# A change to a kernel

A Trainium2 kernel in raw Bass. Each change is traced through the code before it is run; then its result is given, and at the end why.

## The inputs

From the reference program:

~~~python
kernel_name = 'mk_conv_preact_d4_conv_nchw128_r2_cf0417'
~~~

The reference program's inputs, by name, type and shape:

~~~text
x: float32 [4, 64, 128, 128]
L0_conv_gn_w: float32 [64]
L0_conv_gn_b: float32 [64]
L0_conv_w1: float32 [64, 64]
L0_conv_b1: float32 [64]
L0_conv_w2: float32 [64, 64]
L0_conv_b2: float32 [64]
L1_conv_w_d: float32 [64, 64, 9]
L1_conv_b_d: float32 [64]
L1_conv_w_u: float32 [64, 64, 9]
L1_conv_b_u: float32 [64]
L1_conv_w_r: float32 [64, 64, 9]
L1_conv_b_r: float32 [64]
L1_conv_w_l: float32 [64, 64, 9]
L1_conv_b_l: float32 [64]
L2_conv_kernel_td: float32 [64, 1, 9, 64]
L2_conv_kernel_dt: float32 [64, 1, 9, 64]
L2_conv_kernel_lr: float32 [64, 1, 9, 64]
L2_conv_kernel_rl: float32 [64, 1, 9, 64]
L3_conv_qkv_w: float32 [192, 64]
L3_conv_qkv_b: float32 [192]
L3_conv_o1_w: float32 [64, 64]
L3_conv_o1_b: float32 [64]
L3_conv_o2_w: float32 [64, 64]
L3_conv_o2_b: float32 [64]
L3_conv_kln_w: float32 [8, 1, 8]
L3_conv_kln_b: float32 [8, 1, 8]
L3_conv_vln_w: float32 [8, 1, 8]
L3_conv_vln_b: float32 [8, 1, 8]
~~~

## The kernel

This version passes the check below. Parts that the changes do not touch are left out, as marked.

~~~python
import math
import numpy as np
import concourse.bass as bass
from concourse import mybir
from contextlib import ExitStack
def build_program(nc, D, out):
    F32, F32R = mybir.dt.float32, mybir.dt.float32r
    ALU, ACT, AX = mybir.AluOpType, mybir.ActivationFunctionType, mybir.AxisListType
    B, C, H, W = 4, 64, 128, 128
    P = 2 * C
    HALF = W // 2
    ROW = B * HALF
    PAIRS = H // 2
    TAPS2 = 5
    PADDED = HALF + 4
    EDGE = 2
    TAP_ORDER = (2, 1, 3, 0, 4)
    CR = 8
    CHUNKS = H // CR
    NT = CR * HALF
    WH = HALF // 2
    RING_ROWS = 64
    LATE_W = WH // 2
    STRIPE_ROWS = 16
    STREAMS = 2 * H // STRIPE_ROWS
    QUADS, LAST_QUADS = 32, 2
    UNITS = QUADS
    ADDS = B * (QUADS - LAST_QUADS) + 2 * LAST_QUADS
    LATE_ADDS = 2 * LAST_QUADS
    WARM_STATS, WARM_BLOCK, WARM_SWEEP, WARM_TURN = 4, 5, 4, 16
    SUMMED = (2, 3)
    EPS = 1e-5
    HEADS, HD = 8, 8
    HU = HD - 1
    KVN = 2 * HEADS * HU
    PARTS = NT // P
    KV_COLS = PARTS * KVN
    GROUPS = 2 * PARTS * 2 * HEADS
    KV_TILES = B * CHUNKS
    KV_BANKS, KV_SLOTS = 3, 4
    GRAM_LAG, SCALE_LAG = 4, 2
    N_PIX = H * W
    sweeps = []
    for layer in (0, 1):
        sweeps += [(layer, "H", False), (layer, "H", True), (layer, "W", False), (layer, "W", True)]
    NS = len(sweeps)
    ctx = ExitStack()
    with ctx:
        def sb(name, shape, dt=F32):
            return ctx.enter_context(nc.sbuf_tensor(name, shape, dt))
        def sem(name):
            return ctx.enter_context(nc.semaphore(name))
# ... lines 53 to 66 left out
        gmats = sb("gmats", [P, 2, P])
        vecs = sb("vecs", [P, 6])
        stats = sb("stats", [P, B, CHUNKS, 6])
        quad_bn = stats[:].rearrange("p b j s -> p (b j) s").rearrange("p (b z) s -> p b z s", b=2)
        sums = sb("sums", [P, 2, B, UNITS])
        first_tile = sb("first_tile", [P, 2, 2])
        minus_shift = sb("minus_shift", [P, B])
        mv = sb("mv", [P, B, 2])
        gn_mean = sb("gn_mean", [P, B])
        gn_var = sb("gn_var", [P, B])
        gn_a = sb("gn_a", [P, B])
        gn_c = sb("gn_c", [P, B])
        gn_t = sb("gn_t", [P, 4, B])
        a1 = sb("a1", [P, B])
        cb = sb("cb", [P, B])
        aff = sb("aff", [P, 2, B])
        eps_t = sb("eps_t", [P, 1])
        ffn1_w = sb("ffn1_w", [P, P])
        ffn2_w = sb("ffn2_w", [P, 2, P])
        ffn1_s = sb("ffn1_s", [P, B, P])
        ffn1_b = sb("ffn1_b", [P, B])
        ring = [0, res[:].rearrange("p r b w -> p (r b w)")]
        def in_ring(n):
            ring[0] += n
            assert ring[0] <= RING_ROWS * B * WH
            return ring[1][:, ring[0] - n:ring[0]]
# ... lines 93 to 122 left out
        BANK = 512
        pair = [ctx.enter_context(nc.psum_tensor(f"banks{2 * i}_{2 * i + 1}", [P, 2 * BANK], F32)) for i in range(4)]
        bank = [pair[i // 2][:, (i % 2) * BANK:(i % 2 + 1) * BANK] for i in range(8)]
        resid = D["resid"]
        x_loaded = [sem(f"x_loaded{j}") for j in range(CHUNKS)]
        consts_loaded = sem("consts_loaded")
        memory_set = sem("memory_set")
        small_operand_ready = sem("small_operand_ready")
        small_product_done = sem("small_product_done")
        variance_ready = sem("variance_ready")
        root_ready = sem("root_ready")
        dve_link = sem("dve_link")
        coefs_ready = sem("coefs_ready")
        ffn_up_done = sem("ffn_up_done")
        hidden_ready = sem("hidden_ready")
        x_scaled = sem("x_scaled")
        x_scaled_by_pool = sem("x_scaled_by_pool")
        ffn_down_done = sem("ffn_down_done")
        ffn_added = sem("ffn_added")
# ... lines 142 to 185 left out
        STEPS = H - 1
        def quad_at(z):
            if z < 16:
                return 1, slice(z * 8, z * 8 + 8), slice(0, WH)
            if z < 24:
                return 0, slice((z - 16) * 16, (z - 15) * 16), slice(16, 32)
            if z < 28:
                return 0, slice((z - 24) * 32, (z - 23) * 32), slice(8, 16)
            lo = 4 if z < 30 else 0
            return 0, slice(z % 2 * 64, z % 2 * 64 + 64), slice(lo, lo + 4)
        def quad_cells(z, b):
            g, rows_, ws = quad_at(z)
            return state[:, rows_, g, b, ws]
        def quad_residual(z, b):
            g, rows_, ws = quad_at(z)
            if z >= 24:
                return late_res[:, rows_, b, ws]
            at = rows_.start % STRIPE_ROWS
            return stripes[quad_stream(z) % 2][:, at:at + rows_.stop - rows_.start, b, ws]
        def quad_stream(z):
            return z // 2 if z < 16 else z - 8
        def steps_before(z):
            return STEPS if z >= 30 else (64, 96, 112, 120)[(z >= 16) + (z >= 24) + (z >= 28)] - 1
        def added_through(layer, z, b):
            return ADDS * layer + (B * z + b + 1 if z < QUADS - LAST_QUADS else B * (QUADS - LAST_QUADS) + 2 * (z - QUADS + LAST_QUADS) + b - 1)
        def due_after(z):
            return 2 * z + (3 if z < 16 else 4)
        def hbase(n):
            return sum(STEPS + (0 if rev else 1) for _, _, rev in sweeps[:n])
        def row_count(n):
            return STEPS * n
        def row_of(rev, i, k):
            return (H - 1 - k) - 2 * i if rev else 2 * i + k
        def tile_of(j, b):
            return half_rows[:, bass.ts(j, 2 * CR), b, :]
        def by_halves(ap):
            return ap.rearrange("p b (g w) -> p g b w", g=2)
        def cells(n, images, i, k, g):
            _, along, rev = sweeps[n]
            if along == "H":
                return state[:, row_of(rev, i, k), :, images, :]
            s = (1 - k) if rev else k
            w = (HALF - 1 - g * WH) - i if rev else i - g * WH if g else i
            return state_b[:, :, s, g, images, w].rearrange("p h b -> p b h")
        def half_of(q, b):
            at = (q + b) % 2
            return slice(at * C, (at + 1) * C)
        def halves(n, i):
            return 1 - i // WH if sweeps[n][2] else i // WH
        def as_cells(n, ap):
            return by_halves(ap) if sweeps[n][1] == "H" else ap
        def slot(n, k):
            return (k + 1) % 2 if sweeps[n][2] else k
        @block.sync
        def _(sp):
# ... lines 241 to 243 left out
            def load_taps(n):
                if n >= 2:
                    sp.wait_ge(conv_done[1], STEPS * (n - 1))
                for q in range(2):
                    for r in range(2):
                        taps = [(s, 2 * s + q - r) for s in range(TAPS2) if 0 <= 2 * s + q - r <= 8]
                        s0, t0, cnt = taps[0][0], taps[0][1], len(taps)
                        sp.dma_start(w_taps[q * C:(q + 1) * C, n % 2, s0:s0 + cnt, r * C:(r + 1) * C],
                                      D["taps"][n, :, t0:t0 + 2 * cnt - 1:2, :]).then_inc(taps_loaded[n % 2], 16)
            sp.wait_ge(memory_set, 19)
            load_taps(0)
            def store_residual_a(j):
                for q in range(2):
                    for r in range(2):
                        src = state[q * C:(q + 1) * C, :, :, :, :].rearrange(
                            "c (j hp r) g b w -> c j hp r (g b w)", r=2, hp=CR // 2)[:, j, :, r, :]
                        dst = resid.rearrange("(j hp) (r c) s n -> j r c s hp n", hp=CR // 2, r=2)[j, r, :, q, :, :]
                        sp.dma_start(dst, src).then_inc(resid_stored, 16)
            with sp.Fori(0, CHUNKS) as j:
                sp.wait_ge(ffn_added, j * B + B)
                store_residual_a(j)
            load_taps(1)
            for layer in (0, 1):
# ... lines 267 to 270 left out
                def turn(m, k):
                    hp = m * -2 + (PAIRS - 1 - k)
                    for s in range(2):
                        for q in range(2):
                            sp.dma_start(state_b[q * C:(q + 1) * C, hp, s, :, :, :],
                                         turn_ring[s * C:(s + 1) * C, k, q, :, :, :]).then_inc(pair_turned[k], 16)
# ... lines 277 to 294 left out
                def load_stripe(q):
                    if q >= 2:
                        sp.wait_ge(resid_added, added_through(layer, 2 * (q - 2) + 1 if q < 10 else q + 6, B - 1))
                    at, g = q % (H // STRIPE_ROWS) * STRIPE_ROWS, 0 if q >= H // STRIPE_ROWS else 1
                    for s in range(2):
                        sp.dma_start(stripes[q % 2].rearrange("p (hp s) b w -> p hp s (b w)", s=2)[:, :, s, :],
                                     resid.rearrange("hp p s n -> p hp s n")
                                     [:, at // 2:(at + STRIPE_ROWS) // 2, s, g * B * WH:(g + 1) * B * WH]).then_inc(stripe_loaded[q % 2], 16)
                def store_half(hp, g, done):
                    for s in range(2):
                        sp.dma_start(resid.rearrange("hp p s n -> p hp s n")[:, hp, s, g * B * WH:(g + 1) * B * WH],
                                     state_b[:, hp, s, g, :, :].rearrange("p hp b w -> p hp (b w)")).then_inc(done, 16)
                def store_upper(q):
                    sp.wait_ge(resid_added, added_through(layer, 2 * q + 1, B - 1))
                    hp = slice(q * STRIPE_ROWS // 2, (q + 1) * STRIPE_ROWS // 2)
                    store_half(hp, 1, upper_stored)
                def cross(hp, g, done):
                    for q in range(2):
                        sp.dma_start(state_b[q * C:(q + 1) * C, hp, 1 - q, g, :, :].rearrange("c hp b w -> c hp (b w)"),
                                     resid.rearrange("hp (r c) s n -> r c hp s n", r=2)
                                     [1 - q, :, hp, q, g * B * WH:(g + 1) * B * WH]).then_inc(done, 16)
# ... lines 316 to 361 left out
        def _(pool):
            nc.gpsimd.memset(eps_t[:], EPS).then_inc(memory_set, 1)
            nc.gpsimd.memset(w_taps[:], 0.0).then_inc(memory_set, 1)
            nc.gpsimd.memset(ffn1_w[:], 0.0).then_inc(memory_set, 1)
            nc.gpsimd.memset(ffn2_w[:], 0.0).then_inc(memory_set, 1)
            for c in range(2):
# ... lines 368 to 380 left out
            def pool_done(ins):
                pool_steps[0] += 1
                ins.then_inc(pool_link, 1)
                pool.wait_ge(pool_link, pool_steps[0])
            def helmert_basis():
                pool.wait_ge(block3_consts_loaded, 16 * 14)
                pool_done(nc.gpsimd.tensor_copy(prefix[:, :, :, 1], plain[:, :, :, 0]))
                for k in range(2, HD):
                    pool_done(nc.gpsimd.tensor_tensor(prefix[:, :, :, k], prefix[:, :, :, k - 1], plain[:, :, :, k - 1], ALU.add))
                for k in range(1, HD):
                    u = helmert[:, :, :, k - 1]
                    norm = 1.0 / math.sqrt(k * (k + 1))
                    pool_done(nc.gpsimd.tensor_scalar(u, plain[:, :, :, k], -k * norm, None, ALU.mult))
                    pool_done(nc.gpsimd.tensor_scalar(prefix[:, :, :, k], prefix[:, :, :, k], norm, None, ALU.mult))
                    last = nc.gpsimd.tensor_tensor(u, u, prefix[:, :, :, k], ALU.add)
                last.then_inc(basis_ready, 1)
            def tails(n):
                slot_ = n % KV_SLOTS
                pool.wait_ge(deviation_ready, n + 1)
                if n >= KV_SLOTS:
                    pool.wait_ge(gram_done, n - KV_SLOTS + 1)
                tail = gram_kv[:, slot_, :, :, :, HU]
                nc.gpsimd.tensor_scalar(tail, sdev[:, slot_, :].rearrange("p (u v h) -> p u v h", v=2, h=HEADS),
                                        EPS, None, ALU.add).then_inc(tails_ready, 1)
                pool.wait_ge(tails_ready, n + 1)
                nc.gpsimd.tensor_tensor(dprod[:, slot_, :].rearrange("p (u h) -> p u h", h=HEADS),
                                        tail[:, :, 0, :], tail[:, :, 1, :], ALU.mult).then_inc(scale_product_ready, 1)
            def scale_x(layer):
                base = B * CHUNKS * layer
                pool.wait_ge(coefs_ready, 5 if layer else 1)
                for j in range(CHUNKS):
                    for b in range(layer, B):
                        pool.wait_ge(ffn_up_done, base + j * B + b + 1)
                        xs = half_rows[:, j * 2 * CR:(j + 1) * 2 * CR, b, :]
                        nc.gpsimd.tensor_scalar(xs, xs, a1[:, b:b + 1], cb[:, b:b + 1], ALU.mult,
                                                ALU.add).then_inc(x_scaled_by_pool, 1)
            scale_x(0)
            def scale_first_row(layer):
                pool.wait_ge(coefs_ready, 2 + layer)
                for c in range(2):
                    pool.wait_ge(row_ready[c], hbase(4 * layer) + 1)
                for b in range(B):
                    xs = state[:, 0, :, b, :]
                    nc.gpsimd.tensor_scalar(xs, xs, gn_a[:, b:b + 1], gn_c[:, b:b + 1], ALU.mult, ALU.add).then_inc(first_row_scaled, 1)
            def add_residual(layer):
                for z in range(QUADS):
                    for c in range(2):
                        pool.wait_ge(row_stored[c], STEPS * (4 * layer + 3) + steps_before(z))
                    if z < 24:
                        q = quad_stream(z)
                        pool.wait_ge(stripe_loaded[q % 2], 32 * (STREAMS // 2 * layer + q // 2 + 1))
                    else:
                        pool.wait_ge(late_loaded, 16 * 16 * (layer + 1))
                    for b in range(0 if z < QUADS - LAST_QUADS else 2, B):
                        nc.gpsimd.tensor_tensor(quad_cells(z, b), quad_cells(z, b), quad_residual(z, b), ALU.add).then_inc(resid_added, 1)
# ... lines 436 to 444 left out
        def _(act):
            act.wait_ge(memory_set, 19)
            for dst, src in ((gmats[:], D["gmats"].rearrange("g p q -> p g q")), (vecs[:], D["vecs"]), (sweep_bias[:], D["sbias"])):
                act.dma_start(dst, src).then_inc(consts_loaded, 16)
            for q in range(2):
                blk = slice(q * C, (q + 1) * C)
                act.dma_start(ffn1_w[blk, blk], D["w1t"]).then_inc(consts_loaded, 16)
                act.dma_start(ffn2_w[blk, 0, blk], D["w2t"]).then_inc(consts_loaded, 16)
                act.dma_start(ffn2_w[blk, 1, blk], D["o2t"]).then_inc(consts_loaded, 16)
                act.dma_start(plain[blk, 0, :, :].rearrange("c g e -> c (g e)"), D["kvt"]).then_inc(block3_consts_loaded, 16)
                act.dma_start(o1_dup[:, q, :], D["o1t"]).then_inc(block3_consts_loaded, 16)
                act.dma_start(o1_t[blk, :], D["o1t"]).then_inc(block3_consts_loaded, 16)
            for dst, src in ((bq[:], D["bq"]), (ln_cols[:], D["ln_cols"]), (ln_tail[:], D["ln_pat"][:, 1, :]), (gmask[:], D["gmask"]),
                             (wq[:], D["wq"]), (wq_t[:], D["wqt"]),
                             (plain[0:C, 1, :, :].rearrange("c g e -> c (g e)"), D["ln_pat"][:, 0, :]),
                             (plain[0:1, 2, :, :].rearrange("c g e -> c (g e)"), D["kvb"])):
                act.dma_start(dst, src).then_inc(block3_consts_loaded, 16)
            def root(k):
                act.wait_ge(variance_ready, k)
                nc.scalar.activation(gn_t[:, 1, :], gn_var[:], ACT.Sqrt, bias=eps_t[:]).then_inc(root_ready, 1)
            root(1)
            root(2)
            def ffn(layer, func):
                base = B * CHUNKS * layer
                act.wait_ge(coefs_ready, 5 if layer else 1)
                def tile(j, b):
                    t = j * B + (b + base)
                    act.wait_ge(ffn_up_done, t + 1)
                    nc.scalar.activation(hid[:, b, :], bank[b], func, bias=ffn1_b[:, b:b + 1]).then_inc(hidden_ready, 1)
                def scale(j):
                    xs = tile_of(j, 0)
                    nc.scalar.activation(xs, xs, ACT.Identity, scale=a1[:, 0:1], bias=cb[:, 0:1]).then_inc(x_scaled, 1)
                def square(j, b):
                    act.wait_ge(ffn_added, j * B + b + 1)
                    act.wait_ge(shift_ready, 1)
                    if not isinstance(j, int) or j > 1:
                        act.wait_ge(ffn_squares_summed, j * 2 + (b - 5))
                    nc.scalar.activation(sq[:, b - 2, 0:NT].rearrange("p (r w) -> p r w", w=WH), tile_of(j, b), ACT.Square,
                                         bias=minus_shift[:, b:b + 1], accum_out=sums[:, 1, b, bass.ds(j, 1)]
                                         ).then_inc(ffn_squares_summed, 1)
                def chunk(j, squares):
                    tile(j, 0)
                    tile(j, 1)
                    if layer:
                        scale(j)
                    if squares:
                        square(j + -1, 2)
                    tile(j, 2)
                    if squares:
                        square(j + -1, 3)
                    tile(j, 3)
                chunk(0, False)
                if layer == 0:
                    chunk(1, False)
                    chunk(2, True)
                with act.Fori(1 if layer else 3, CHUNKS) as j:
                    chunk(j, layer == 0)
                if layer == 0:
                    for b in (2, 3):
                        square(CHUNKS - 1, b)
            ffn(0, ACT.Relu)
            def rows(n):
                layer, along, rev = sweeps[n]
                first, start = n % 4 == 0, row_count(n)
                if first:
                    root(3 + layer)
                    act.wait_ge(coefs_ready, 2 + layer)
                    if layer == 0:
                        act.wait_ge(resid_stored, 16 * 4 * CHUNKS)
                    else:
                        act.wait_ge(upper_crossed, 32 * H // STRIPE_ROWS)
                        act.wait_ge(first_crossed, 32)
                if n % 4 == 2:
                    for k in range(2):
                        act.wait_ge(pair_turned[k], 64 * (PAIRS // 2) * (layer + 1))
# ... lines 520 to 522 left out
                def row(i, k, g):
                    if first:
                        for b in range(B):
                            src = state[:, row_of(rev, i, k), :, b, :]
                            last = nc.scalar.activation(biased_row[:, k, b, :].rearrange("p (g w) -> p g w", g=2), src,
                                                        ACT.Identity, scale=gn_a[:, b:b + 1], bias=aff[:, 0, b:b + 1])
                        last.then_inc(biased_row_ready, 1)
                        return
                    nc.scalar.activation(as_cells(n, biased_row[:, k, :, :]), cells(n, slice(0, B), i, k, g), ACT.Identity,
                                         bias=sweep_bias[:, n:n + 1]).then_inc(biased_row_ready, 1)
                if first:
                    for b in range(B):
# ... lines 535 to 545 left out
                def next_row(i, k, g=0):
                    for c in range(2):
                        act.wait_ge(row_ready[c], i * 2 + (hbase(n) + k - 2 + (0 if rev else 1)))
                        if not isinstance(i, int) or STEPS * n + k:
                            act.wait_ge(row_stored[c], i * 2 + (STEPS * n + k - 2))
                    row(i, k, g)
# ... lines 552 to 575 left out
            def quad_sum(layer, z, b):
                at = 2 * QUADS * layer + 2 * z + b - 2
                act.wait_ge(resid_added, added_through(layer, z, b))
                if at >= 4:
                    act.wait_ge(quad_summed, at - 3)
                    act.wait_ge(squares_summed, at - 3 - (2 if z == 1 else 0))
                src = quad_cells(z, b)
                nc.scalar.activation(bank[2 + b][:, z % 2 * 256:z % 2 * 256 + 256].rearrange("p (r w) -> p r w", w=src.shape[-1]),
                                     src, ACT.Identity, accum_out=sums[:, 0, b, z:z + 1]).then_inc(quad_summed, 1)
            def quad_square(layer, z, b):
                at = 2 * QUADS * layer + 2 * z + b - 2
                if at >= 4:
                    act.wait_ge(squares_summed, at - 3)
                act.wait_ge(shift_ready, layer + 2)
                src = quad_cells(z, b)
                nc.scalar.activation(bank[4 + b][:, z % 2 * 256:z % 2 * 256 + 256].rearrange("p (r w) -> p r w", w=src.shape[-1]),
                                     src, ACT.Square, bias=minus_shift[:, b:b + 1],
                                     accum_out=sums[:, 1, b, z:z + 1]).then_inc(squares_summed, 1)
            def quad_moments(layer, z, b):
                quad_sum(layer, z, b)
                if z == 1 and b == 3:
                    for z0 in range(2):
                        quad_square(layer, z0, 2)
                        quad_square(layer, z0, 3)
                elif z > 1:
                    quad_square(layer, z, b)
            def last_quads(layer):
                for z in range(QUADS - LAST_QUADS, QUADS):
                    for b in (2, 3):
                        quad_moments(layer, z, b)
            for n in range(4):
                rows(n)
            last_quads(0)
            for n in range(4, 8):
                rows(n)
            last_quads(1)
            root(5)
            act.wait_ge(bias_products_done, 1)
            nc.scalar.activation(bias_rows[:].rearrange("p b n -> p (b n)"), bank[4][:, 0:B * KVN], ACT.Copy).then_inc(bias_rounded, 1)
            def kv_banks(n):
                return pair[n % KV_BANKS][:].rearrange("p (q n) -> p q n", q=2)[:, :, 0:KV_COLS]
            def kv_square(n):
                act.wait_ge(kv_done, n + 1)
                if n >= 2:
                    act.wait_ge(group_sums_ready, n - 1)
                nc.scalar.activation(sq[:, n % 2, :].rearrange("p (q n) -> p q n", q=2), kv_banks(n), ACT.Square).then_inc(kv_squared, 1)
            def kv_root(n):
                act.wait_ge(group_sums_ready, n + 1)
                if n >= KV_SLOTS:
                    act.wait_ge(tails_ready, n - KV_SLOTS + 1)
                nc.scalar.activation(sdev[:, n % KV_SLOTS, :], ssum[:, n % KV_SLOTS, :], ACT.Sqrt, scale=1.0 / HU).then_inc(deviation_ready, 1)
            def kv_copy(n):
                if n >= KV_SLOTS:
                    act.wait_ge(gram_done, n - KV_SLOTS + 1)
                nc.scalar.activation(gram_kv[:, n % KV_SLOTS, :, :, :, 0:HU].rearrange("p (q t) v h e -> p q (t v h) e", q=2),
                                     kv_banks(n).rearrange("p q (g e) -> p q g e", e=HU), ACT.Copy).then_inc(kv_copied, 1)
# ... lines 632 to 634 left out
                    kv_root(n - 1)
                kv_copy(n)
            kv_root(KV_TILES - 1)
            act.wait_ge(gram_done, KV_TILES)
            nc.scalar.activation(gram_one.rearrange("p b n -> p (b n)")[:, 0:B * C], bank[6][:, 0:B * C], ACT.Copy).then_inc(gram_copied, 1)
            ffn(1, ACT.Gelu)
        @block.tensor
        def _(pe):
            steps = [0]
            def stat_product(g, cols):
                steps[0] += 1
                pe.wait_ge(small_operand_ready, steps[0])
                nc.tensor.matmul(bank[7][:, 0:cols.shape[-1]], gmats[:, g, :], cols, start=True, stop=True).then_inc(small_product_done, 1)
            def keep_warm(products):
                for _ in range(products):
                    nc.tensor.matmul(bank[5][:, 0:P], gmats[:, 0, :], ones[:].bitcast(F32), start=True, stop=True)
            pe.wait_ge(consts_loaded, 16 * 9)
            stat_product(0, mv[:, :, 0])
            stat_product(0, gn_t[:, 3, :])
            stat_product(1, gn_t[:, 2, :])
            keep_warm(WARM_STATS)
            steps[0] += 1
            pe.wait_ge(small_operand_ready, steps[0])
            nc.tensor.matmul(bank[7][:, 0:B], ffn1_w[:], aff[:, 1, :], start=True, stop=True).then_inc(small_product_done, 1)
            keep_warm(WARM_BLOCK)
            def ffn(layer):
                base = B * CHUNKS * layer
                pe.wait_ge(coefs_ready, 5 if layer else 1)
                def up(j, b):
                    for q in range(2):
                        src, dst = slice(q * C, (q + 1) * C), half_of(q, b)
                        last = nc.tensor.matmul(bank[b][dst], ffn1_s[src, b, src],
                                                half_rows[src, j * 2 * CR:(j + 1) * 2 * CR, b, :], start=True, stop=True)
                    last.then_inc(ffn_up_done, 1)
                def down(j, b):
                    pe.wait_ge(hidden_ready, base + j * B + b + 1)
                    if j:
                        pe.wait_ge(ffn_added, base + (j - 1) * B + b + 1)
                    for q in range(2):
                        src, dst = half_of(q, b), slice(q * C, (q + 1) * C)
                        last = nc.tensor.matmul(bank[B + b][dst], ffn2_w[src, layer, src], hid[src, b, :], start=True, stop=True)
                    last.then_inc(ffn_down_done, 1)
                for j in range(CHUNKS):
                    for first in (0, 2):
                        up(j, first)
                        up(j, first + 1)
                        if first:
                            down(j, 0)
                            down(j, 1)
                        elif j:
                            down(j - 1, 2)
                            down(j - 1, 3)
                down(CHUNKS - 1, 2)
                down(CHUNKS - 1, 3)
            ffn(0)
            def conv(n, c, k, hcount):
                par, src = slot(n, k), slot(n, 1 - k)
                out_ps = bank[2 * c + par][:, 0:2 * HALF].rearrange("p (b w) -> p b w", b=2)
                pe.wait_ge(row_ready[c], hcount)
                for at, s in enumerate(TAP_ORDER):
                    lo, hi = max(0, EDGE - s), min(HALF, HALF + EDGE - s)
                    for q in range(2):
                        blk = slice(q * C, (q + 1) * C)
                        last = nc.tensor.matmul(out_ps[blk, :, lo:hi], w_taps[:, n % 2, s, blk], x_row[c][src][:, :, s + lo:s + hi],
                                                start=at == 0, stop=at == TAPS2 - 1)
                last.then_inc(conv_done[c], 1)
            def sweep(n):
                rev = sweeps[n][2]
                before = hbase(n) + (0 if rev else 1)
                pe.wait_ge(taps_loaded[n % 2], 64 * (n // 2 + 1))
                for c in range(2):
                    conv(n, c, 1, before)
                with pe.Fori(1, PAIRS) as i:
                    for k in range(2):
                        for c in range(2):
                            conv(n, c, k, i * 2 + (before + k - 1))
            for n in range(NS):
                if n % 4 == 0:
                    stat_product(0, mv[:, :, 0])
                    stat_product(0, gn_t[:, 3, :])
                    keep_warm(WARM_SWEEP)
                sweep(n)
                if n % 4 == 1:
                    keep_warm(WARM_TURN)
            stat_product(0, mv[:, :, 0])
            stat_product(0, gn_t[:, 3, :])
            def operands():
                steps[0] += 1
                pe.wait_ge(small_operand_ready, steps[0])
            pe.wait_ge(weights_folded, 1)
            pe.wait_ge(basis_ready, 1)
            for b in range(B):
                at = bank[4][:, b * KVN:(b + 1) * KVN].rearrange("p (g e) -> p g e", e=HU)
                nc.tensor.matmul(at, gnc_cols[:, b, :], helmert[0:C, 0, :, 0:HU], start=True, stop=False)
                last = nc.tensor.matmul(at, ones[0:C, :].bitcast(F32), helmert[0:C, 2, :, 0:HU], start=False, stop=True)
            last.then_inc(bias_products_done, 1)
            nc.tensor.matmul(bank[7][0:C, 0:B], wq_t[:], gn_c[0:C, :], start=True, stop=True).then_inc(small_product_done, 1)
            keep_warm(WARM_BLOCK)
            def kv_products(n):
                b, j = n % B, n // B
                if n >= KV_BANKS:
                    pe.wait_ge(kv_copied, n - KV_BANKS + 1)
                for q in range(2):
                    blk = slice(q * C, (q + 1) * C)
# ... lines 739 to 751 left out
            def gram(n):
                b, slot_ = n % B, n % KV_SLOTS
                pe.wait_ge(v_scaled, n + 1)
                for t in range(PARTS):
                    for q in range(2):
# ... lines 757 to 763 left out
                last.then_inc(gram_done, 1)
            pe.wait_ge(bias_ready, 1)
            for n in range(KV_TILES):
                if n == KV_BANKS - 1:
                    operands()
                    nc.tensor.matmul(bank[6][:, 0:C], uv[:, 0, :], wq[:], start=True, stop=True)
                    nc.tensor.matmul(bank[6][:, C:2 * C], uv[:, 1, :], o1_t[0:C, :], start=True, stop=True)
                    nc.tensor.matmul(bank[6][:, 2 * C:2 * C + B], uv[:, 0, :], q_col[:], start=True, stop=True).then_inc(small_product_done, 1)
                kv_products(n)
                if n >= GRAM_LAG:
# ... lines 774 to 778 left out
            for b in range(B):
                at = b // 2 * BANK + b % 2 * (P + 1)
                last = nc.tensor.matmul(pair[0][:, at:at + P + 1], gram_sb[:, b, :], q_ext[:, b, :], start=True, stop=True)
            last.then_inc(small_product_done, 1)
            operands()
            for b in range(B):
                nc.tensor.matmul(bank[2][:, b * C:(b + 1) * C], r_sb[:, b, 0:P], v_o1[:, 0, :], start=True, stop=True)
            nc.tensor.matmul(bank[3][:, 0:B], v_o1[:].rearrange("p r n -> p (r n)"), r_sb[:, :, P], start=False,
                             stop=True).then_inc(small_product_done, 1)
            keep_warm(WARM_BLOCK)
            ffn(1)
        @block.vector
        def _(dve):
            chain = [0]
            def link(ins):
                chain[0] += 1
                ins.then_inc(dve_link, 1)
                dve.wait_ge(dve_link, chain[0])
            gp, gq, rt = [0], [0], [0]
            def to_pe(ins):
                ins.then_inc(small_operand_ready, 1)
                gq[0] += 1
                dve.wait_ge(small_product_done, gq[0])
            def rsqrt(dst, var):
                nc.vector.tensor_copy(gn_var[:], var).then_inc(variance_ready, 1)
                rt[0] += 1
                dve.wait_ge(root_ready, rt[0])
                link(nc.vector.reciprocal(dst, gn_t[:, 1, :]))
            def from_bn_stats():
                for b in range(B):
                    ins = nc.vector.bn_aggr(mv[:, b, :], stats[:, b, :, :].rearrange("p j s -> p (j s)"))
                to_pe(ins)
            def group_norm():
                link(nc.vector.tensor_copy(gn_mean[:], bank[7][:, 0:B]))
                link(nc.vector.tensor_tensor(gn_t[:, 0, :], mv[:, :, 0], gn_mean[:], ALU.subtract))
                link(nc.vector.tensor_tensor(gn_t[:, 0, :], gn_t[:, 0, :], gn_t[:, 0, :], ALU.mult))
                to_pe(nc.vector.tensor_tensor(gn_t[:, 3, :], gn_t[:, 0, :], mv[:, :, 1], ALU.add))
                rsqrt(gn_a[:], bank[7][:, 0:B])
                link(nc.vector.scalar_tensor_tensor(gn_c[:], gn_mean[:], -1.0, gn_a[:], ALU.mult, ALU.mult))
            def layernorm_affines():
                dve.wait_ge(basis_ready, 1)
                for v in range(2):
                    ins = nc.vector.tensor_scalar(uv[:, v, :], helmert[0:C, 1, :, :].rearrange("p g e -> p (g e)"),
                                                  ln_cols[:, 2 * v:2 * v + 1], None, ALU.mult)
                link(ins)
                for v in range(2):
                    ins = nc.vector.scalar_tensor_tensor(uv[:, v, :], ln_tail[:], ln_cols[:, 2 * v + 1:2 * v + 2],
                                                         uv[:, v, :], ALU.mult, ALU.add)
                link(ins)
            for j in range(CHUNKS):
                dve.wait_ge(x_loaded[j], 16)
                for b in range(B):
                    ins = nc.vector.bn_stats(stats[:, b, j, :], tile_of(j, b))
            link(ins)
            dve.wait_ge(consts_loaded, 16 * 9)
            from_bn_stats()
            link(nc.vector.tensor_scalar(sweep_nbias[:], sweep_bias[:], -1.0, None, ALU.mult))
            group_norm()
            link(nc.vector.tensor_tensor(gn_t[:, 2, :], gn_var[:], gn_a[:], ALU.mult))
            to_pe(nc.vector.tensor_tensor(gn_t[:, 2, :], gn_t[:, 2, :], gn_a[:], ALU.mult))
            rsqrt(gn_t[:, 3, :], bank[7][:, 0:B])
            gw, gb, b1, b2 = (vecs[:, i:i + 1] for i in range(4))
            link(nc.vector.tensor_scalar(gn_t[:, 3, :], gn_t[:, 3, :], gw, None, ALU.mult))
            link(nc.vector.tensor_tensor(aff[:, 0, :], gn_a[:], gn_t[:, 3, :], ALU.mult))
            link(nc.vector.tensor_tensor(aff[:, 1, :], gn_c[:], gn_t[:, 3, :], ALU.mult))
            to_pe(nc.vector.tensor_scalar(aff[:, 1, :], aff[:, 1, :], gb, None, ALU.add))
            link(nc.vector.tensor_scalar(ffn1_b[:], bank[7][:, 0:B], b1, None, ALU.add))
            for b in range(B):
                nc.vector.tensor_scalar(ffn1_s[:, b, :], ffn1_w[:], aff[:, 0, b:b + 1], None, ALU.mult)
            link(nc.vector.tensor_scalar(a1[:], gn_a[:], 1.0, None, ALU.add))
            nc.vector.tensor_scalar(cb[:], gn_c[:], b2, None, ALU.add).then_inc(coefs_ready, 1)
            def ffn(layer, with_stats):
                base = B * CHUNKS * layer
                def add(j, b, summed):
                    if layer and b == 0:
                        dve.wait_ge(x_scaled, j + 1)
                    else:
                        dve.wait_ge(x_scaled_by_pool, j * (B - layer) + (B * CHUNKS * layer + b + 1 - layer))
                    dve.wait_ge(ffn_down_done, j * B + (base + b + 1))
                    xs = tile_of(j, b)
                    ps = bank[B + b].rearrange("p (r w) -> p r w", w=WH)
                    if summed:
                        nc.vector.scalar_tensor_tensor(xs, ps, 1.0, xs, ALU.mult, ALU.add,
                                                       accum_out=sums[:, 0, b, bass.ds(j, 1)]).then_inc(ffn_added, 1)
                        return
                    nc.vector.tensor_tensor(xs, ps, xs, ALU.add).then_inc(ffn_added, 1)
                    if with_stats:
                        dve.wait_ge(ffn_added, j * B + (base + b + 1))
                        nc.vector.bn_stats(stats[:, b, j, :], xs).then_inc(dve_link, 1)
                if not with_stats:
                    with dve.Fori(0, CHUNKS) as j:
                        for b in range(B):
                            add(j, b, False)
                    return
                for b in range(B):
                    add(0, b, False)
                chain[0] += B
                dve.wait_ge(dve_link, chain[0])
                for b in SUMMED:
                    ins = nc.vector.bn_aggr(mv[:, b, :], stats[:, b, 0, :])
                link(ins)
                nc.vector.tensor_scalar(minus_shift[:, 2:4], mv[:, 2:4, 0], -1.0, None, ALU.mult).then_inc(shift_ready, 1)
                link(nc.vector.tensor_scalar(first_tile[:], mv[:, 2:4, :].rearrange("p b s -> p s b"), 1.0 / CHUNKS, None, ALU.mult))
                with dve.Fori(1, CHUNKS) as j:
                    for b in range(B):
                        add(j, b, b in SUMMED)
                chain[0] += (CHUNKS - 1) * (B - len(SUMMED))
                dve.wait_ge(dve_link, chain[0])
                for b in range(B):
                    if b not in SUMMED:
                        nc.vector.bn_aggr(mv[:, b, :], stats[:, b, :, :].rearrange("p j s -> p (j s)"))
                dve.wait_ge(ffn_added, B * CHUNKS)
                dve.wait_ge(ffn_squares_summed, len(SUMMED) * (CHUNKS - 1))
                means = gn_t[:, 2:4, 2:4]
                link(nc.vector.tensor_reduce(means, sums[:, :, 2:4, 1:CHUNKS], axis=AX.X, op=ALU.add))
                link(nc.vector.scalar_tensor_tensor(means, means, 1.0 / (CR * HALF * CHUNKS), first_tile[:], ALU.mult, ALU.add))
                nc.vector.tensor_copy(mv[:, 2:4, 0], gn_t[:, 2, 2:4])
                link(nc.vector.tensor_tensor(gn_t[:, 0, 2:4], gn_t[:, 2, 2:4], minus_shift[:, 2:4], ALU.add))
                link(nc.vector.tensor_tensor(gn_t[:, 0, 2:4], gn_t[:, 0, 2:4], gn_t[:, 0, 2:4], ALU.mult))
                to_pe(nc.vector.tensor_tensor(mv[:, 2:4, 1], gn_t[:, 3, 2:4], gn_t[:, 0, 2:4], ALU.subtract))
            ffn(0, True)
            def sweep(n):
# ... lines 901 to 932 left out
                    def turned_pair(i, k, left):
                        if left is not None:
                            dve.wait_ge(pair_turned[k], left)
                        for r in range(2):
                            for c in range(2):
                                step(i, r, c, 0, k)
# ... lines 939 to 943 left out
                elif n % 4 == 3:
# ... lines 945 to 948 left out
                    for i in range(WH, PAIRS):
                        for k in range(2):
# ... lines 951 to 955 left out
                            if 2 * (i - WH) + k == due_after(0) + 1:
                                dve.wait_ge(quad_summed, 2 * QUADS * layer + 2)
                                nc.vector.tensor_scalar(minus_shift[:, 2:4], sums[:, 0, 2:4, 0], -1.0 / (CR * WH), None,
                                                        ALU.mult).then_inc(shift_ready, 1)
                else:
                    for start, stop in ((1, WH), (WH, PAIRS)):
# ... lines 962 to 965 left out
            def quad_stats(layer, z, b):
                if z < QUADS - LAST_QUADS:
                    dve.wait_ge(resid_added, added_through(layer, z, b))
                src = quad_cells(z, b)
                nc.vector.bn_stats(quad_bn[:, b, z, :], src).then_inc(quad_stats_done, 1)
# ... lines 971 to 993 left out
            for layer in range(2):
                group_norm()
                nc.vector.tensor_scalar(aff[:, 0, :], gn_c[:], sweep_bias[:, 4 * layer:4 * layer + 1], None,
                                        ALU.add).then_inc(coefs_ready, 1)
                for n in range(4 * layer, 4 * layer + 4):
                    if n == 6:
# ... lines 1000 to 1002 left out
            group_norm()
            nc.vector.tensor_copy(gnc_cols[:], gn_c[0:C, :].unsqueeze(2).to_broadcast([C, B, P])).then_inc(weights_folded, 1)
            for b in range(B):
                ins = nc.vector.tensor_scalar(kvw_s[:, b, :].rearrange("p (g e) -> p g e", e=HU), helmert[:, 0, :, 0:HU],
# ... lines 1007 to 1014 left out
            gq[0] += 1
            dve.wait_ge(small_product_done, gq[0])
            nc.vector.tensor_scalar(q_col[:], bank[7][0:C, 0:B], bq[:], None, ALU.add).then_inc(small_operand_ready, 1)
            link(nc.vector.tensor_scalar(a1[:], gn_a[:], 1.0, None, ALU.add))
            nc.vector.tensor_scalar(cb[:], gn_c[:], vecs[:, 5:6], None, ALU.add).then_inc(coefs_ready, 1)
            for b in range(B):
                ins = nc.vector.tensor_scalar(o1_a[:, b, :], o1_t[:], gn_a[:, b:b + 1], None, ALU.mult)
            gq[0] += 1
            dve.wait_ge(small_product_done, gq[0])
            nc.vector.tensor_copy(q_ext[:, :, 0:P].rearrange("p b (r n) -> p b r n", r=2),
                                  bank[6][:, 0:C].unsqueeze(1).unsqueeze(1).to_broadcast([P, B, 2, C]))
            nc.vector.tensor_scalar(v_o1[:], bank[6][:, C:2 * C].unsqueeze(1).to_broadcast([P, 2, C]), 1.0 / N_PIX, None, ALU.mult)
            link(nc.vector.tensor_copy(q_ext[:, :, P], bank[6][:, 2 * C:2 * C + B]))
            def kv_sum(n):
                dve.wait_ge(kv_squared, n + 1)
                if n >= KV_SLOTS:
                    dve.wait_ge(deviation_ready, n - KV_SLOTS + 1)
                nc.vector.tensor_reduce(ssum[:, n % KV_SLOTS, :], sq[:, n % 2, :].rearrange("p (g e) -> p g e", e=HU),
                                        axis=AX.X, op=ALU.add).then_inc(group_sums_ready, 1)
            def kv_scale(n):
                slot_ = n % KV_SLOTS
                dve.wait_ge(scale_product_ready, n + 1)
                nc.vector.reciprocal(rkv[:, slot_, :], dprod[:, slot_, :]).then_inc(inverse_ready, 1)
                dve.wait_ge(inverse_ready, n + 1)
                dve.wait_ge(kv_copied, n + 1)
                v = gram_kv[:, slot_, :, 1, :, :]
                by = rkv[:, slot_, :].rearrange("p (u h) -> p u h", h=HEADS).unsqueeze(3).to_broadcast([P, 2 * PARTS, HEADS, HD])
                nc.vector.tensor_tensor(v, v, by, ALU.mult).then_inc(v_scaled, 1)
            for n in range(KV_TILES):
                kv_sum(n)
# ... lines 1045 to 1067 left out
def kernel(**inputs):
# ... lines 1069 to 1071 left out
    B, C, H, W = f["x"].shape
# ... lines 1073 to 1078 left out
    arrays["sbias"] = np.stack([np.tile(f[f"L1_conv_b_{d}"], 2) for d in "durl"] + [np.tile(zero, 2)] * 4, axis=1)
# ... lines 1080 to 1082 left out
    arrays["vecs"] = np.stack([np.tile(f[n], 2) for n in ("L0_conv_gn_w", "L0_conv_gn_b", "L0_conv_b1", "L0_conv_b2",
# ... lines 1084 to 1101 left out
    D = {k[:-3]: nc.dram_tensor(k, v.shape, mybir.dt.from_np(v.dtype), kind="ExternalInput").ap() for k, v in arrays.items()}
    D["resid"] = nc.dram_tensor("resid", (H // 2, 2 * C, 2, B * W // 2), mybir.dt.float32).ap()
    out = nc.dram_tensor("out_y", (2 * C, H * B * W // 2), mybir.dt.float32, kind="ExternalOutput").ap()
# ... lines 1105 to 1109 left out
~~~

## The check

Each version is built for the chip and then run in the instruction-level simulator with its race detector on. The run must end, and the outputs must be finite and agree with the reference within bounds. A version can fail by a data race, a semaphore race, a deadlock, NaN or inf, wrong values, a read of memory that it has not written, or a refusal by the build. The simulator fills memory that was never written with NaN and refuses most reads of bytes that still belong to an earlier tile. The race detector takes semaphore waits and drains, with what follows from them, as order. Queue order serves between TensorE's matmuls and transposes, except in the row-tile case below; on another engine it does not order a compute instruction's write after an earlier compute instruction's read, whatever the distance. It also counts as data races, when nothing orders them, two engines on one PSUM bank and 32-partition quadrant, reads included; two matmuls from different row tiles of one tiling mode into one bank and quadrant; and two Pool instructions in which different Q7 cores both read or both write the same 16 partitions, the cores being counted from each operand's start partition. A wait on an engine's compute instruction covers its earlier compute instructions. Most reads of SBUF or PSUM bytes last written under another tensor's name are refused, padding included.

## Change 1, to the kernel above

~~~diff
--- before.py
+++ after.py
@@ -27,6 +27,8 @@
     UNITS = QUADS
     ADDS = B * (QUADS - LAST_QUADS) + 2 * LAST_QUADS
     LATE_ADDS = 2 * LAST_QUADS
+    VAR_AT, LEVEL_AT, BIAS_AT = B, 2 * B, 3 * B
+    WARM_FIRST = 2
     WARM_STATS, WARM_BLOCK, WARM_SWEEP, WARM_TURN = 4, 5, 4, 16
     SUMMED = (2, 3)
     EPS = 1e-5
@@ -73,7 +75,6 @@
         minus_shift = sb("minus_shift", [P, B])
         mv = sb("mv", [P, B, 2])
         gn_mean = sb("gn_mean", [P, B])
-        gn_var = sb("gn_var", [P, B])
         gn_a = sb("gn_a", [P, B])
         gn_c = sb("gn_c", [P, B])
         gn_t = sb("gn_t", [P, 4, B])
@@ -129,7 +130,6 @@
         memory_set = sem("memory_set")
         small_operand_ready = sem("small_operand_ready")
         small_product_done = sem("small_product_done")
-        variance_ready = sem("variance_ready")
         root_ready = sem("root_ready")
         dve_link = sem("dve_link")
         coefs_ready = sem("coefs_ready")
@@ -459,11 +459,11 @@
                              (plain[0:C, 1, :, :].rearrange("c g e -> c (g e)"), D["ln_pat"][:, 0, :]),
                              (plain[0:1, 2, :, :].rearrange("c g e -> c (g e)"), D["kvb"])):
                 act.dma_start(dst, src).then_inc(block3_consts_loaded, 16)
-            def root(k):
-                act.wait_ge(variance_ready, k)
-                nc.scalar.activation(gn_t[:, 1, :], gn_var[:], ACT.Sqrt, bias=eps_t[:]).then_inc(root_ready, 1)
-            root(1)
-            root(2)
+            def root(products, at):
+                act.wait_ge(small_product_done, products)
+                nc.scalar.activation(gn_t[:, 1, :], bank[7][:, at:at + B], ACT.Sqrt, bias=eps_t[:]).then_inc(root_ready, 1)
+            root(2, VAR_AT)
+            root(3, LEVEL_AT)
             def ffn(layer, func):
                 base = B * CHUNKS * layer
                 act.wait_ge(coefs_ready, 5 if layer else 1)
@@ -507,7 +507,7 @@
                 layer, along, rev = sweeps[n]
                 first, start = n % 4 == 0, row_count(n)
                 if first:
-                    root(3 + layer)
+                    root(6 + 2 * layer, VAR_AT)
                     act.wait_ge(coefs_ready, 2 + layer)
                     if layer == 0:
                         act.wait_ge(resid_stored, 16 * 4 * CHUNKS)
@@ -609,7 +609,7 @@
             for n in range(4, 8):
                 rows(n)
             last_quads(1)
-            root(5)
+            root(10, VAR_AT)
             act.wait_ge(bias_products_done, 1)
             nc.scalar.activation(bias_rows[:].rearrange("p b n -> p (b n)"), bank[4][:, 0:B * KVN], ACT.Copy).then_inc(bias_rounded, 1)
             def kv_banks(n):
@@ -641,22 +641,27 @@
         @block.tensor
         def _(pe):
             steps = [0]
-            def stat_product(g, cols):
+            def stat_products():
                 steps[0] += 1
                 pe.wait_ge(small_operand_ready, steps[0])
-                nc.tensor.matmul(bank[7][:, 0:cols.shape[-1]], gmats[:, g, :], cols, start=True, stop=True).then_inc(small_product_done, 1)
+                nc.tensor.matmul(bank[7][:, 0:B], gmats[:, 0, :], mv[:, :, 0], start=True, stop=True).then_inc(small_product_done, 1)
+                nc.tensor.matmul(bank[7][:, VAR_AT:VAR_AT + B], gmats[:, 0, :], mv[:, :, 1], start=True, stop=False)
+                steps[0] += 1
+                pe.wait_ge(small_operand_ready, steps[0])
+                nc.tensor.matmul(bank[7][:, VAR_AT:VAR_AT + B], gmats[:, 0, :], gn_t[:, 3, :], start=False, stop=True).then_inc(small_product_done, 1)
             def keep_warm(products):
                 for _ in range(products):
                     nc.tensor.matmul(bank[5][:, 0:P], gmats[:, 0, :], ones[:].bitcast(F32), start=True, stop=True)
             pe.wait_ge(consts_loaded, 16 * 9)
-            stat_product(0, mv[:, :, 0])
-            stat_product(0, gn_t[:, 3, :])
-            stat_product(1, gn_t[:, 2, :])
+            stat_products()
+            steps[0] += 1
+            pe.wait_ge(small_operand_ready, steps[0])
+            nc.tensor.matmul(bank[7][:, LEVEL_AT:LEVEL_AT + B], gmats[:, 1, :], gn_t[:, 2, :], start=True, stop=True).then_inc(small_product_done, 1)
             keep_warm(WARM_STATS)
             steps[0] += 1
             pe.wait_ge(small_operand_ready, steps[0])
-            nc.tensor.matmul(bank[7][:, 0:B], ffn1_w[:], aff[:, 1, :], start=True, stop=True).then_inc(small_product_done, 1)
-            keep_warm(WARM_BLOCK)
+            nc.tensor.matmul(bank[7][:, BIAS_AT:BIAS_AT + B], ffn1_w[:], aff[:, 1, :], start=True, stop=True).then_inc(small_product_done, 1)
+            keep_warm(WARM_FIRST)
             def ffn(layer):
                 base = B * CHUNKS * layer
                 pe.wait_ge(coefs_ready, 5 if layer else 1)
@@ -710,14 +715,12 @@
                             conv(n, c, k, i * 2 + (before + k - 1))
             for n in range(NS):
                 if n % 4 == 0:
-                    stat_product(0, mv[:, :, 0])
-                    stat_product(0, gn_t[:, 3, :])
+                    stat_products()
                     keep_warm(WARM_SWEEP)
                 sweep(n)
                 if n % 4 == 1:
                     keep_warm(WARM_TURN)
-            stat_product(0, mv[:, :, 0])
-            stat_product(0, gn_t[:, 3, :])
+            stat_products()
             def operands():
                 steps[0] += 1
                 pe.wait_ge(small_operand_ready, steps[0])
@@ -795,12 +798,13 @@
                 ins.then_inc(dve_link, 1)
                 dve.wait_ge(dve_link, chain[0])
             gp, gq, rt = [0], [0], [0]
+            def from_pe():
+                gq[0] += 1
+                dve.wait_ge(small_product_done, gq[0])
             def to_pe(ins):
                 ins.then_inc(small_operand_ready, 1)
-                gq[0] += 1
-                dve.wait_ge(small_product_done, gq[0])
-            def rsqrt(dst, var):
-                nc.vector.tensor_copy(gn_var[:], var).then_inc(variance_ready, 1)
+                from_pe()
+            def rsqrt(dst):
                 rt[0] += 1
                 dve.wait_ge(root_ready, rt[0])
                 link(nc.vector.reciprocal(dst, gn_t[:, 1, :]))
@@ -809,11 +813,11 @@
                     ins = nc.vector.bn_aggr(mv[:, b, :], stats[:, b, :, :].rearrange("p j s -> p (j s)"))
                 to_pe(ins)
             def group_norm():
+                link(nc.vector.tensor_tensor(gn_t[:, 0, :], mv[:, :, 0], bank[7][:, 0:B], ALU.subtract))
+                nc.vector.tensor_tensor(gn_t[:, 3, :], gn_t[:, 0, :], gn_t[:, 0, :], ALU.mult).then_inc(small_operand_ready, 1)
                 link(nc.vector.tensor_copy(gn_mean[:], bank[7][:, 0:B]))
-                link(nc.vector.tensor_tensor(gn_t[:, 0, :], mv[:, :, 0], gn_mean[:], ALU.subtract))
-                link(nc.vector.tensor_tensor(gn_t[:, 0, :], gn_t[:, 0, :], gn_t[:, 0, :], ALU.mult))
-                to_pe(nc.vector.tensor_tensor(gn_t[:, 3, :], gn_t[:, 0, :], mv[:, :, 1], ALU.add))
-                rsqrt(gn_a[:], bank[7][:, 0:B])
+                from_pe()
+                rsqrt(gn_a[:])
                 link(nc.vector.scalar_tensor_tensor(gn_c[:], gn_mean[:], -1.0, gn_a[:], ALU.mult, ALU.mult))
             def layernorm_affines():
                 dve.wait_ge(basis_ready, 1)
@@ -834,19 +838,20 @@
             from_bn_stats()
             link(nc.vector.tensor_scalar(sweep_nbias[:], sweep_bias[:], -1.0, None, ALU.mult))
             group_norm()
-            link(nc.vector.tensor_tensor(gn_t[:, 2, :], gn_var[:], gn_a[:], ALU.mult))
-            to_pe(nc.vector.tensor_tensor(gn_t[:, 2, :], gn_t[:, 2, :], gn_a[:], ALU.mult))
-            rsqrt(gn_t[:, 3, :], bank[7][:, 0:B])
+            link(nc.vector.tensor_tensor(gn_t[:, 2, :], bank[7][:, VAR_AT:VAR_AT + B], gn_a[:], ALU.mult))
+            nc.vector.tensor_tensor(gn_t[:, 2, :], gn_t[:, 2, :], gn_a[:], ALU.mult).then_inc(small_operand_ready, 1)
             gw, gb, b1, b2 = (vecs[:, i:i + 1] for i in range(4))
-            link(nc.vector.tensor_scalar(gn_t[:, 3, :], gn_t[:, 3, :], gw, None, ALU.mult))
-            link(nc.vector.tensor_tensor(aff[:, 0, :], gn_a[:], gn_t[:, 3, :], ALU.mult))
-            link(nc.vector.tensor_tensor(aff[:, 1, :], gn_c[:], gn_t[:, 3, :], ALU.mult))
-            to_pe(nc.vector.tensor_scalar(aff[:, 1, :], aff[:, 1, :], gb, None, ALU.add))
-            link(nc.vector.tensor_scalar(ffn1_b[:], bank[7][:, 0:B], b1, None, ALU.add))
+            nc.vector.tensor_scalar(a1[:], gn_a[:], 1.0, None, ALU.add)
+            link(nc.vector.tensor_scalar(cb[:], gn_c[:], b2, None, ALU.add))
+            from_pe()
+            rsqrt(gn_t[:, 3, :])
+            link(nc.vector.scalar_tensor_tensor(aff[:, 1, :], gn_t[:, 3, :], gw, gn_c[:], ALU.mult, ALU.mult))
+            nc.vector.tensor_scalar(aff[:, 1, :], aff[:, 1, :], gb, None, ALU.add).then_inc(small_operand_ready, 1)
+            link(nc.vector.scalar_tensor_tensor(aff[:, 0, :], gn_t[:, 3, :], gw, gn_a[:], ALU.mult, ALU.mult))
             for b in range(B):
                 nc.vector.tensor_scalar(ffn1_s[:, b, :], ffn1_w[:], aff[:, 0, b:b + 1], None, ALU.mult)
-            link(nc.vector.tensor_scalar(a1[:], gn_a[:], 1.0, None, ALU.add))
-            nc.vector.tensor_scalar(cb[:], gn_c[:], b2, None, ALU.add).then_inc(coefs_ready, 1)
+            from_pe()
+            nc.vector.tensor_scalar(ffn1_b[:], bank[7][:, BIAS_AT:BIAS_AT + B], b1, None, ALU.add).then_inc(coefs_ready, 1)
             def ffn(layer, with_stats):
                 base = B * CHUNKS * layer
                 def add(j, b, summed):
~~~

### Trace

1. The hunks, in order.
- Constants: `VAR_AT, LEVEL_AT, BIAS_AT` = 4, 8, 12; `WARM_FIRST = 2`.
- `gn_var` and the semaphore `variance_ready` are removed.
- ScalarE `root(products, at)` waits on `small_product_done` and reads `bank[7][:, at:at + B]`. Calls: (2, 4), (3, 8), (6, 4), (8, 4), (10, 4).
- TensorE `stat_products()`: mean into `bank[7]` columns 0:4, then a two-matmul group into 4:8, its first matmul without a wait or increment. The level product goes to 8:12, the bias product to 12:16, followed by `keep_warm(WARM_FIRST)`.
- The sweep loop and the tail call `stat_products()`.
- VectorE: `from_pe()` is split out of `to_pe`; `rsqrt` loses its copy.
- `group_norm` reads `bank[7][:, 0:B]` twice; the copy into `gn_mean` now follows the increment of `small_operand_ready`.
- The first coefficient block is reordered; `coefs_ready` moves to the `ffn1_b` write.

2. Semaphore counts. Does `steps` still match the increments of `small_operand_ready`? TensorE waits for 1 and 2 in the first `stat_products`, 3 for level, 4 for bias. VectorE increments at `bn_aggr` (1), the square into `gn_t[:, 3, :]` (2), the second multiply into `gn_t[:, 2, :]` (3), the add of `gb` (4). `small_product_done` goes 1 mean, 2 variance, 3 level, 4 bias. At n = 0 it goes 5, 6; at n = 4, 7, 8; after the loop 9, 10. `root(6 + 2 * layer, VAR_AT)` gives 6 and 8, the last is 10: each names a variance product. `gq` advances once in `to_pe` and once in the `from_pe()` of `group_norm`, two per norm as before, then 3 and 4 in the first block. Each increment depends on the wait before it, so no wait can be met by another increment and none is left unmet. The `to_pe` that opens the later norms lies in lines left out.

3. Legality and space. Columns 0:16 of 512 fit in bank 7. The `tensor_tensor` subtract takes `mv` from SBUF and one input from PSUM, and so does the multiply of `bank[7][:, VAR_AT:VAR_AT + B]` by `gn_a`; the Trainium skill, page "PSUM — Partial Sum Buffer", allows VectorE one PSUM tensor input. ScalarE reads fp32 at byte offsets 16 and 32, element aligned. SBUF use shrinks. These operands are legal.

4. Accumulation bits. The mean matmul has `start=True`; the next, also `start=True`, clears the written-bits of bank 7 but leaves the data in 0:4, then writes 4:8 and sets the bits there. The third, `start=False`, adds onto 4:8. No matmul falls between the two. The sum is gmat·var + gmat·(mean − group mean)², which equals the old gmat·(var + dev²) by linearity. The values hold in columns 4:8.

5. First trip through bank 7. TensorE issues, after `small_operand_ready >= 1`:
- M1 `matmul(bank[7][:, 0:B], ...).then_inc(small_product_done, 1)`
- M2 `matmul(bank[7][:, VAR_AT:VAR_AT + B], gmats[:, 0, :], mv[:, :, 1], start=True, stop=False)`, with no wait before it and no increment.

VectorE passes `dve.wait_ge(small_product_done, 1)` on M1, runs the `sweep_nbias` link, then reads `bank[7][:, 0:B]` in `tensor_tensor(gn_t[:, 0, :], mv[:, :, 0], bank[7][:, 0:B], ALU.subtract)`. Is this read ordered against M2? After M2: the only wait VectorE has passed names M1, and a wait covers that instruction and earlier ones; M2 is later. Before M2: the last wait ahead of M2 is `small_operand_ready >= 1`, raised by `bn_aggr`, which precedes the read. Neither direction is ordered. M2's output has `gmats[:, 0, :]` as a [128, 128] stationary operand, so it writes all 128 partitions, four quadrants, of bank 7; the read covers the same 128 partitions. The columns are disjoint (4:8 against 0:4), but the same page of the Trainium skill states that two engines on one bank and quadrant collide even at different addresses, and the check counts that pair as a data race. This pair exists on every schedule.

6. The moved copy. `link(nc.vector.tensor_copy(gn_mean[:], bank[7][:, 0:B]))` is issued after the square that raises `small_operand_ready` to 2. M3, `matmul(bank[7][:, VAR_AT:VAR_AT + B], ..., gn_t[:, 3, :], start=False, stop=True)`, waits only for that 2. The copy comes after the incrementing instruction, so M3's wait does not cover it, and the wait for `small_product_done >= 2` in `from_pe()` comes after the copy. VectorE reads bank 7 while TensorE writes it: a second unordered pair, likely to overlap in time as well.

7. ScalarE against the same copy. `root(2, VAR_AT)` waits for M3, which is ordered after the square but not after the copy. ScalarE's read of columns 4:8 and VectorE's read of columns 0:4 share bank 7 and all quadrants, and the check counts reads against reads. That makes a third pair with nothing between them.

8. The remaining bank 7 accesses in the first block. The read of 4:8 for `gn_t[:, 2, :]` follows `root_ready >= 1` and precedes, through its `link`, the increment to 3 that releases the level matmul: ordered on both sides. `root(3, LEVEL_AT)` follows that matmul; the bias matmul waits for 4, raised after `dve.wait_ge(root_ready, 2)`. The `ffn1_b` read follows `from_pe()` at 4. These close.

9. SBUF neighbours. `root(3, ...)` overwrites `gn_t[:, 1, :]`; the first reciprocal read it under `link`, ahead of increment 3, product 3 and the ScalarE wait. `rsqrt(gn_t[:, 3, :])` overwrites what M3 read, after `small_product_done >= 3`. `a1` and `cb` read `gn_a` and `gn_c`, both linked earlier. `aff[:, 1, :]` is linked before the add, `aff[:, 0, :]` before the `ffn1_s` loop. `coefs_ready` sits on the last VectorE instruction of the block and so covers `a1`, `cb` and `ffn1_s`. M2 reads `mv[:, :, 1]`, written by `bn_aggr` under increment 1. In the FFN tail `mv[:, 2:4, 1]` is written by the `to_pe` instruction itself, the rest by the `bn_aggr` instructions before it. The algebra `gn_t3 * gw * gn_c + gb` and `gn_t3 * gw * gn_a` matches the old lines.

10. Later trips. At counts 5/6, 7/8 and 9/10 the same `stat_products` and `group_norm` run, so the pairs of steps 5 to 7 recur; there no `sweep_nbias` instruction stands before the first read in the printed lines. The shorter `keep_warm(WARM_FIRST)` writes bank 5 from TensorE alone and changes only timing.

11. Weighing. Counts, operands, space and values hold, so no refusal, hang or wrong sum is expected ahead of the first norm. The first fault met is step 5: M2's write to bank 7 against VectorE's subtract reading bank 7, unordered on every schedule. Step 6's copy against M3 follows within a few instructions, then step 7. The run is forecast to stop on a PSUM bank conflict in the first `group_norm`, reported as a data race.

Verdict before the run: it fails with a data race (chance of passing: 3 in 100).

### Result

The version failed with a data race.

~~~text
PsumBankConflict: PSUM bank conflict (core 0): DVE READ(banks6_7) and the earlier PE WRITE(banks6_7) both use PSUM bank 7, partitions 0-31, and nothing orders them: the earlier instruction is PE instruction #2 and engine DVE is only synchronized with PE instructions through #1.
Prior Instruction I-5925 :  PE Matmult out=[dt.float32@banks6_7_set+516:[[1024, 128], [1, 4]]] in=[dt.float32@mv_set+1:[[8, 128], [2, 4]], dt.float32@gmats_set:[[256, 128], [1, 128]]] start_tensor_calc=True stop_tensor_calc=False tile_size=(128, 128) tile_position=(0, 0) 
Current Instruction I-9823 : DVE TensorTensor wait:S[dve_link]>=2 out=[dt.float32@gn_t_set:[[16, 128], [1, 4]]] in=[dt.float32@mv_set:[[8, 128], [2, 4]], dt.float32@banks6_7_set+512:[[1024, 128], [1, 4]]] op=AluOpType.subtract  update:S[dve_link]++1
~~~

## Trying a fix

Step 5: PE #2 is M2, writing at +516 (`VAR_AT`); DVE's `subtract` at +512 knows only PE #1, M1. Count M2 instead, which covers M1. Steps 6 and 7 need both mean reads before the square's increment, so the copy moves ahead.

~~~diff
--- before.py
+++ after.py
@@ -645,6 +645,6 @@
                 steps[0] += 1
                 pe.wait_ge(small_operand_ready, steps[0])
-                nc.tensor.matmul(bank[7][:, 0:B], gmats[:, 0, :], mv[:, :, 0], start=True, stop=True).then_inc(small_product_done, 1)
-                nc.tensor.matmul(bank[7][:, VAR_AT:VAR_AT + B], gmats[:, 0, :], mv[:, :, 1], start=True, stop=False)
+                nc.tensor.matmul(bank[7][:, 0:B], gmats[:, 0, :], mv[:, :, 0], start=True, stop=True)
+                nc.tensor.matmul(bank[7][:, VAR_AT:VAR_AT + B], gmats[:, 0, :], mv[:, :, 1], start=True, stop=False).then_inc(small_product_done, 1)
                 steps[0] += 1
                 pe.wait_ge(small_operand_ready, steps[0])
@@ -814,7 +814,7 @@
                 to_pe(ins)
             def group_norm():
+                nc.vector.tensor_copy(gn_mean[:], bank[7][:, 0:B])
                 link(nc.vector.tensor_tensor(gn_t[:, 0, :], mv[:, :, 0], bank[7][:, 0:B], ALU.subtract))
                 nc.vector.tensor_tensor(gn_t[:, 3, :], gn_t[:, 0, :], gn_t[:, 0, :], ALU.mult).then_inc(small_operand_ready, 1)
-                link(nc.vector.tensor_copy(gn_mean[:], bank[7][:, 0:B]))
                 from_pe()
                 rsqrt(gn_a[:])
~~~

Both mean reads now follow M2 and precede the square that releases M3, and `root` follows M3. M2's `start=True` clears bits, not the mean's data. Product counts stay 1 to 10, and the link on the subtract covers the copy. The remaining risk is the left-out quad tail: M2 reads `mv[:, :, 1]` at its first increment, which likely covers that write. No second fault is visible in the printed lines. Chance of passing: 87 in 100.

The patched version passed the check.

The pass confirms the two moves together and supports the forecast's guess about `mv[:, :, 1]` in left-out lines; neither hunk was run alone, and the patched version was not run on a chip. The patch cures the fault. It gives up the subtract's overlap with M2 and the placing of the `gn_mean` copy behind the square.

## Why change 1 failed

The deciding rule is in the Trainium skill, page "PSUM — Partial Sum Buffer": two engines on one bank and 32-partition quadrant collide even at disjoint columns. Before the change, every statistics matmul into bank 7 had its own wait and increment, paired by `to_pe`.

A chip is exposed too: by that page such accesses, where they overlap in time, raise `PSUM_COLLISION` and can return wrong data. Whether this pair overlaps on a chip is not run.

The trace in hindsight. Step 5 decided it. One statement in step 2 is false: "The `to_pe` that opens the later norms lies in lines left out". The one for count 5 is printed at the end of VectorE's `ffn`; only those for counts 7 and 9 are left out, and steps 2 and 10 rest on them there.

The pairs of steps 6 and 7 hold by the code but were not seen in a run, since the check stopped earlier. The patched version has neither: both mean reads precede the increment that releases the accumulating matmul, and `root(2, VAR_AT)` follows that matmul. Its pass with the same count arguments in the waits supports the counts of step 2.

To carry over. When a change packs several small results into column ranges of one PSUM bank, or adds a matmul without its own wait and increment, list every access to that bank by engine and check that each cross-engine pair that shares a quadrant is ordered by semaphore waits, directly or through a chain; disjoint columns in the same bank and quadrant do not separate them.
